# Three-layer graph network with edge sums by destination and node normalisation

A Trainium2 kernel in raw Bass, and a series of changes to it. Each change is traced through the code, then its result is given.

Each of the three layers streams 3125 edge tiles of 128 edges through a ring of four slots: the Pool queue gathers source rows, and the tensor engine multiplies each tile by the one-hot `hit` into `sum_ps`. The sums collect in `by_rank`; the tensor engine then transposes them in 14 groups of 7 blocks, the scalar engine copies each group into a staging buffer with two halves, and SP stores it into `sums[l]` in DRAM. Pool gathers the rows back in node order into `fetched`, and the vector engine builds `cat` from them for the node matmul and the normalisation. Engines are ordered only by explicit semaphores, many of them one per layer, and a DMA adds 16 when it completes. A setup phase before the layers computes ranks and places through matmuls into `stat_ps` and `out_ps`.

## The inputs

The reference program's inputs, by name, type and shape:

~~~text
x: float32 [12500, 64]
src: int32 [400000]
dst: int32 [400000]
edge_attr_32: float32 [400000, 32]
L0_gnn_u: float32 [16, 32]
L0_gnn_W1: float32 [192, 64]
L0_gnn_b1: float32 [64]
L0_gnn_W2: float32 [160, 64]
L0_gnn_b2: float32 [64]
L1_gnn_W1: float32 [64, 64]
L1_gnn_b1: float32 [64]
L1_gnn_We1: float32 [32, 64]
L1_gnn_be1: float32 [64]
L1_gnn_bias1: float32 [64]
L1_gnn_W2: float32 [64, 64]
L1_gnn_b2: float32 [64]
L1_gnn_We2: float32 [32, 64]
L1_gnn_be2: float32 [64]
L1_gnn_bias2: float32 [64]
L1_gnn_g1: float32 [64]
L1_gnn_beta1: float32 [64]
L1_gnn_g2: float32 [64]
L1_gnn_beta2: float32 [64]
~~~

## The kernel

This version passes the check below. Parts that the changes do not touch are left out, as marked.

~~~python
import concourse.bass as bass
from concourse import mybir
from contextlib import ExitStack
N, E, P, F, C, G = 12500, 400000, 128, 64, 32, 32
TILES = E // P
S = 5
STEPS = TILES // S
RING = 4
HEAD = 1 + RING
ITERS = (STEPS - HEAD) // RING
assert STEPS == HEAD + ITERS * RING
USES = [len(range(u, STEPS, RING)) for u in range(RING)]
NB = -(-N // P)
NPAD = NB * P
GB = 7
NG = NB // GB
GW = GB * F
REST = N - (NB - 1) * P
PARTS = 3
WIN = PARTS * F // 2
STACK = 3
SPAN = NPAD + P
W0 = F + C
CAT = F + C + 2
ROWS = 125
PER = TILES // ROWS
SCRATCH = 3 * PER * P
EPS = 1e-5
def build(nc, a, out):
    fp32, i32, bf16 = mybir.dt.float32, mybir.dt.int32, mybir.dt.bfloat16
    ALU, ACT, AX = mybir.AluOpType, mybir.ActivationFunctionType, mybir.AxisListType
    ctx = ExitStack()
    with ctx:
        def sb(name, shape, dt=fp32):
            return ctx.enter_context(nc.sbuf_tensor(name, shape, dt))
        def ps(name, shape):
            return ctx.enter_context(nc.psum_tensor(name, shape, fp32))
        def sem(name):
            return ctx.enter_context(nc.semaphore(name))
        def dram(name, shape, dt=fp32):
            return nc.dram_tensor(name, shape, dt).ap()
# ... lines 42 to 107 left out
        def part(n, parts=P):
            nonlocal at
            at += n
            return scratch[0:parts, at - n:at]
# ... lines 112 to 115 left out
        assert at <= NB * F and NB * F + TILES <= SCRATCH
        hit = sb("hit", [P, 2, S, P])
        summed_in = sb("summed_in", [P, 2, S, F])
        message = sb("message", [P, RING, S, W0])
        node_idx = sb("node_idx", [P, 2, GB], i32)
        fetched = sb("fetched", [P, 2, GB, W0])
        cat = sb("cat", [P, 2, GB, CAT])
        window_b = window.rearrange("p u s w -> p (u s w)").bitcast(bf16)\
            .rearrange("p (u s w) -> p u s w", u=RING, s=S)
        terms_b = by_rank[:, 0:NB * WIN].bitcast(bf16).rearrange("p (b w) -> p b w", b=NB)
        def within(of, at, n, parts=P):
            return of[:, :, :, :].rearrange("p u s w -> p (u s w)")[0:parts, at:at + n]
        cat_t = sb("cat_t", [CAT, 2, GB * P])
        y = within(message, 0, 2 * GW).rearrange("p (h q f) -> p h q f", h=2, q=GB)
        z = within(message, 2 * GW, 2 * GW).rearrange("p (h q f) -> p h q f", h=2, q=GB)
        m7 = sb("m7", [P, 5, GB])
        m14 = sb("m14", [P, 5, 2 * GB])
        mean = sb("mean", [P, F])
        var = sb("var", [P, F])
        dev = sb("dev", [P, F])
        gain = sb("gain", [P, F])
        pre_ps = ps("pre_ps", [P, 2, 512])
        sum_ps = ps("sum_ps", [P, 4, 512])
        turn_ps = sum_ps[:, 2:4, :]
        out_ps = ps("out_ps", [P, 512])
        stat_ps = ps("stat_ps", [P, 512])
        turn = turn_ps.rearrange("p h n -> p (h n)")
        stage = [of[:, 0:GB * W0].rearrange("p (q w) -> p q w", w=W0) for of in
                 (rows.rearrange("p u s f -> p (u s f)"), hit.rearrange("p h s e -> p (h s e)"))]
        pre_wide = pre_ps[:, :, :].rearrange("p h n -> p (h n)")
        weights_in = sem("weights_in")
        firsts_in = sem("firsts_in")
        dst_in = sem("dst_in")
        xt_in = [sem(f"xt_in{h}") for h in range(2)]
        xn_in = sem("xn_in")
        tile_rows_in = [sem(f"tile_rows_in{h}") for h in range(2)]
        b_out = [sem(f"b_out{h}") for h in range(2)]
        pad_out = sem("pad_out")
        ranked_out = sem("ranked_out")
        first_rank_out = sem("first_rank_out")
        ranks_in = sem("ranks_in")
        places_out = sem("places_out")
        consts = sem("consts")
        pool_step = sem("pool_step")
        dve_step = sem("dve_step")
        act_step = sem("act_step")
        hot = sem("hot")
# ... lines 163 to 229 left out
        class Count:
            def __init__(self, engine, own):
                self.engine, self.own, self.base, self.n = engine, own, 0, 0
            def note(self, ins):
                ins.then_inc(self.own, 1)
                self.n += 1
            def wait(self):
                self.engine.wait_ge(self.own, self.base + self.n)
            def link(self, ins):
                self.note(ins)
                self.wait()
        def loop(engine, times, body, count=None, per=None):
            start = count.n if count else 0
            body(0, True)
            if per is None:
                per = count.n - start if count else 0
            begin = count.n - per if count else 0
            with engine.Fori(1, times) as i:
                if count:
                    count.base, count.n = i * per + begin, 0
                body(i, False)
            if count:
                assert count.n == per, count.n
                count.base, count.n = 0, begin + times * per
        class Step:
            def __init__(self, i, j):
                self.i, self.j = i, j
                self.number, self.slot, self.turn = i * RING + j, j % RING, i + j // RING
                self.half = j % 2
                self.pair = self.slot - self.half
            def __add__(self, d):
                return Step(self.i, self.j + d)
            @property
            def opens_pair(self):
                return self.half == 0
            @property
            def both(self):
                return 1 if isinstance(self.number, int) and self.number == STEPS - 1 else 2
            @property
            def real(self):
                return not isinstance(self.number, int) or 0 <= self.number < STEPS
            def loads(self, l, each=16):
                return (self.turn + l * USES[self.slot]) * each + each
            def pair_loads(self, l=0):
                return (self.turn + l * USES[self.pair]) * 16 + 16
        def pipeline(engine, body, lead=0, lag=0):
            for n in range(-lead, HEAD):
                body(Step(0, n))
            tail = -(-lead // RING) or 1
            with engine.Fori(1, ITERS + 1 - tail) as i:
                for j in range(1, RING + 1):
                    body(Step(i, j))
            for n in range(STEPS - tail * RING, STEPS + lag):
                body(Step(0, n))
        def wait(engine, on, value):
            if not isinstance(value, int) or value > 0:
                engine.wait_ge(on, value)
        def column(table, k):
            return table[:, bass.ds(k, 1)]
        def over(row, shape, axis):
            return row.unsqueeze(axis).to_broadcast(shape)
        block = ctx.enter_context(nc.Block())
        def wait_for_table(engine, l):
            if l == 0:
                engine.wait_ge(b_out[1], 16 * NG // 2)
            else:
                engine.wait_ge(table_out[l - 1], 16 * (NG, NG // 2)[l - 1])
        def store_b(sp, g):
            sp.dma_start(source_table[0][g * GB * P:(g + 1) * GB * P, :].rearrange("(b p) f -> p b f", p=P),
                         b_rows[:, g % 2, :, :]).then_inc(b_out[g % 2], 16)
        def turned(g):
            to = (turn, pre_wide)[g % 2]
            return to[:, 0:GB * P].rearrange("p (q w) -> p q w", w=P)
        @block.sync
        def _(sp):
            rank_regs = [ctx.enter_context(sp.register(f"rank{s}")) for s in range(S)]
            sp.dma_start(tile_firsts[:, :], a["first_steps"].rearrange("(q c) -> q c", c=PER)).then_inc(firsts_in, 16)
            loads = [
                (w_ab[:, 0:F], a["L0_gnn_W1"][0:F, :]), (w_ab[:, F:2 * F], a["L0_gnn_W1"][F:2 * F, :]),
# ... lines 309 to 326 left out
            for to, of in loads:
                sp.dma_start(to, of).then_inc(weights_in, 16)
            assert len(loads) == N_WEIGHTS
            sp.dma_start(dst_i, a["dst_steps"].rearrange("(q c) e -> q (c e)", c=PER)).then_inc(dst_in, 16)
            sp.dma_start(tile_behind[:, :], a["behind_steps"].rearrange("(q c) -> q c", c=PER)).then_inc(dst_in, 16)
            for g in range(NG):
                h = g % 2
# ... lines 334 to 341 left out
            def load_index(m):
                sp.dma_start(index[:, m.slot:m.slot + m.both, :], a["src_steps"][bass.ds(m.number, m.both), :, :]
                             .rearrange("k p s -> p k s")).then_inc(index_in[m.slot], 16)
            for n in range(0, RING, 2):
                load_index(Step(0, n))
            sp.wait_ge(places_b_made, 1)
            sp.dma_start(place_rows.rearrange("(q c) e -> q (c e)", c=PER), places_b).then_inc(places_out, 16)
            sp.dma_start(ranked[NPAD:NPAD + P, :], cat[:, 0, 0:2, :].rearrange("p q w -> p (q w)")[:, 0:WIN]).then_inc(pad_out, 16)
            sp.wait_ge(first_known, 1)
# ... lines 351 to 353 left out
            sp.wait_ge(first_rank_out, 16)
            sp.wait_ge(places_kept, PER)
            sp.wait_ge(places_out, 16)
            sp.dma_start(tile_ranks, first_rank.rearrange("q c -> (q c)").unsqueeze(0)).then_inc(ranks_in, 16)
# ... lines 358 to 362 left out
            for l in range(3):
                if l:
                    wait_for_table(sp, l)
                def steps(at, l=l):
# ... lines 367 to 373 left out
                    if l == 0 and m.real:
                        wait(sp, pre_done, m.number - RING + 1)
                        sp.reg_load(rank_regs, tile_ranks[:, bass.ds(m.number * S, S)])
                        for s in range(S):
                            r = sp.snap(rank_regs[s], min_val=0, max_val=NPAD)
                            sp.dma_start(window[:, m.slot, s, :], ranked[bass.ds(r, P), :])\
                                .then_inc(window_in[m.slot], 16)
                        wait(sp, spread_made, m.number - RING + 1)
                        sp.dma_start(place_row[:, m.slot, :], place_rows[bass.ds(m.number * S, S), :]
                                     .rearrange("s e -> (s e)").partition_broadcast(P))\
                            .then_inc(place_row_in[m.slot], 16)
                    m = at + 4
                    if l == 0 and m.real and m.opens_pair:
                        wait(sp, pre_done, m.number - RING + 2)
                        sp.dma_start(eat[:, m.slot:m.slot + m.both, :, :],
                                     a["edge_t_steps"][bass.ds(m.number, m.both), :, :, :]
                                     .rearrange("k c n e -> c k n e")).then_inc(eat_in[m.slot], 16)
                    if l == 1 and m.real:
                        wait(sp, tile_summed[l], (m.number - RING + 1) * S)
                        sp.dma_start(message[:, m.slot, :, F:W0], a["edge_steps"][bass.ds(m.number, 1), :, :, :]
                                     .rearrange("k p s c -> (k p) s c")).then_inc(ea_in[m.slot], 16)
                pipeline(sp, steps, lead=6)
                for g in range(NG):
                    sp.wait_ge(rank_kept[l], g + 1)
                    sp.dma_start(sums[l][g * GB * P:(g + 1) * GB * P, :].rearrange("(b p) w -> p b w", p=P),
                                 stage[g % 2][:, :, 0:width[l]]).then_inc(sums_out[l][g % 2], 16)
                if l == 0:
                    for g in range(NG + 2):
                        if g < NG:
                            if g >= 2:
                                sp.wait_ge(node_out[0], g - 1)
                            sp.dma_start(xt[:, g % 2, :], a["x_t"][:, g * GB * P:(g + 1) * GB * P])\
                                .then_inc(xt2_in[g % 2], 16)
                        if g >= 2:
                            sp.wait_ge(x1_made, g - 1)
                            b0 = (g - 2) * GB
                            sp.dma_start(source_table[1][b0 * P:(b0 + GB) * P, :].rearrange("(b p) f -> p b f", p=P),
                                         xn[:, b0:b0 + GB, :]).then_inc(table_out[0], 16)
                if l == 1:
                    for g in range(NG // 2):
                        sp.wait_ge(conv_ready, g + 1)
                        b0 = g * 2 * GB
                        sp.dma_start(source_table[2][b0 * P:(b0 + 2 * GB) * P, :].rearrange("(b p) f -> p b f", p=P),
                                     conv[:, b0:b0 + 2 * GB, :]).then_inc(table_out[1], 16)
# ... lines 418 to 424 left out
            sp.wait_ge(out_done, 16 * (NG // 2 + 1))
        @block.gpsimd
        def _(pool):
            for m in (tri, ident, before, shift, wrap, ones):
                nc.gpsimd.memset(m[:, :], 0.0 if m in (ident, shift, wrap) else 1.0).then_inc(pool_step, 1)
            nc.gpsimd.memset(unreal[:, :], -1.0).then_inc(pool_step, 1)
            exact = dict(allow_small_or_imprecise_dtypes=True)
            nc.gpsimd.iota(along[:, :], pattern=[[1, P]], base=0, channel_multiplier=0, **exact).then_inc(consts, 1)
            nc.gpsimd.iota(node[:, :], pattern=[[P, NB]], base=0, channel_multiplier=1, **exact).then_inc(consts, 1)
            nc.gpsimd.iota(lane[:, :], pattern=[[1, 1]], base=0, channel_multiplier=1, **exact).then_inc(consts, 1)
            pool.wait_ge(pool_step, 7)
            for m, op, fill, base, ch, st in ((tri, ALU.is_ge, 0.0, 0, 1, -1), (ident, ALU.not_equal, 1.0, 0, 1, -1),
                                              (before, ALU.is_ge, 0.0, -1, -1, 1), (shift, ALU.not_equal, 1.0, -1, 1, -1),
                                              (wrap, ALU.not_equal, 1.0, P - 1, 1, -1),
                                              (unreal, ALU.is_ge, 0.0, -REST, 1, 0)):
                nc.gpsimd.affine_select(out=m[:, :], in_=m[:, :], compare_op=op, fill=fill, base=base,
                                        pattern=[[st, P]], channel_multiplier=ch).then_inc(consts, 1)
            pool.wait_ge(tile_known, 1)
            dst_rows = a["dst_rows"]
            for g in range(NG):
                if g >= 2:
                    pool.wait_ge(rows_compared, g - 1)
                for q in range(GB):
                    b = g * GB + q
                    nc.gpsimd.indirect_dma_start(
                        tile_rows[:, g % 2, q, :], None, dst_rows[:, :],
                        bass.IndirectOffsetOnAxis(ap=tile_of[:, b:b + 1], axis=0)).then_inc(tile_rows_in[g % 2], 16)
            pool.wait_ge(place_known, 1)
            pool.wait_ge(ab_kept, NG)
            pool.wait_ge(term_low, NG)
            for b in range(NB):
                nc.gpsimd.indirect_dma_start(
                    ranked[:, :], bass.IndirectOffsetOnAxis(ap=place[:, b:b + 1], axis=0),
                    terms[:, b, :], None).then_inc(ranked_out, 16)
            for h in range(2):
                pool.wait_ge(b_out[h], 16 * NG // 2)
            for l in range(3):
                def steps(at, l=l):
                    wait(pool, added if l == 0 else tile_summed[l],
                         (at.number - RING + 1) * (1 if l == 0 else S))
                    pool.wait_ge(index_in[at.pair], at.pair_loads(l))
                    pool.nop(nofuse=True)
                    for s in range(S):
                        to = message[:, at.slot, s, 0:F] if l == 1 else rows[:, at.slot, s, :]
                        nc.gpsimd.indirect_dma_start(
                            to, None, source_table[l][:, :],
                            bass.IndirectOffsetOnAxis(ap=index[:, at.slot, s:s + 1], axis=0))\
                            .then_inc(rows_in[l][at.slot], 16)
                pipeline(pool, steps)
                for g in range(NG):
                    h = g % 2
                    if g >= 2:
                        pool.wait_ge(cat_made[l], g - 1)
                    nc.gpsimd.tensor_copy(node_idx[:, h, :], rank_i[:, g * GB:(g + 1) * GB]).then_inc(idx_copied[l], 1)
                    pool.wait_ge(idx_copied[l], g + 1)
                    pool.wait_ge(sums_out[l][h], 16 * (g // 2 + 1))
                    pool.nop(nofuse=True)
                    for q in range(GB):
                        nc.gpsimd.indirect_dma_start(
                            fetched[:, h, q, 0:width[l]], None, sums[l][0:(g + 1) * GB * P, :],
                            bass.IndirectOffsetOnAxis(ap=node_idx[:, h, q:q + 1], axis=0))\
                            .then_inc(fetched_in[l][h], 16)
        @block.tensor
        def _(pe):
            mm = nc.tensor.matmul
            pe.wait_ge(hot, 1)
            for c in range(PER):
                last_mm = mm(stat_ps[:, 0:NB], oh_lo[:, c, :], oh_hi[:, c, :], start=(c == 0), stop=(c == PER - 1))
            last_mm.then_inc(counted, 1)
            pe.wait_ge(consts, N_CONSTS)
            pe.wait_ge(counts_kept, 1)
            mm(stat_ps[:, 128:128 + NB], before[:, :], t[0][:, :], start=True, stop=True)
            mm(stat_ps[:, 256:256 + NB], ones[:, :], t[0][:, :], start=True, stop=True).then_inc(prefixed, 1)
            pe.wait_ge(weights_in, 16 * N_WEIGHTS)
            pe.wait_ge(globals_ready, 1)
            for g in range(NG):
                h = g % 2
                to = (turn, pre_wide)[h]
                pe.wait_ge(xt_in[h], 16 * (g // 2 + 1))
                if g >= 2:
                    pe.wait_ge(ab_kept, g - 1)
                for q in range(GB):
                    xb = xt[:, h, q * P:(q + 1) * P]
                    mm(to[:, q * P:q * P + F], xb, w_ab[:, 0:F], start=True, stop=False)
                    mm(to[:, q * P:q * P + F], glob_b[:, :], w_glob[0][:, :], start=False, stop=True)
                    last_mm = mm(to[:, q * P + F:(q + 1) * P], xb, w_ab[:, F:2 * F], start=True, stop=True)
                last_mm.then_inc(ab_done, 1)
            pe.wait_ge(first_known, 1)
            mm(stat_ps[:, 0:NB], shift[:, :], first[:, 0:NB], start=True, stop=False)
            mm(stat_ps[:, 0:NB], wrap[:, :], first[:, 1:NB + 1], start=False, stop=True).then_inc(last_ps, 1)
            pe.wait_ge(some_known, 1)
            mm(stat_ps[:, 128:128 + NB], before[:, :], some[:, :], start=True, stop=True)
            mm(stat_ps[:, 256:256 + NB], ones[:, :], some[:, :], start=True, stop=True).then_inc(rank_ps, 1)
            pe.wait_ge(moves_known, 1)
            mm(out_ps[0:ROWS, 0:1], tri[0:ROWS, 0:ROWS], moves_upto[:, PER - 1:PER], start=True, stop=True)\
                .then_inc(row_moves_ps, 1)
            pe.wait_ge(places_known, 1)
            for c in range(PER):
                if c >= 2:
                    pe.wait_ge(places_kept, c - 1)
                elif c == 0:
                    pe.wait_ge(ab_kept, NG)
                nc.tensor.transpose(turn_ps[:, c % 2, 0:ROWS], starts[:, c * P:(c + 1) * P], ident[0:ROWS, 0:ROWS])\
                    .then_inc(places_turned, 1)
            def before_relu(m):
                pe.wait_ge(eat_in[m.pair], m.pair_loads())
                wait(pe, added, m.number - 1)
                pe.wait_ge(spread_made, m.number + 1)
                pe.wait_ge(window_in[m.slot], m.loads(0, 16 * S))
                for q in range(0, S, STACK):
                    n = min(STACK, S - q)
                    mm(pre_ps[:, m.half, q * F:(q + n) * F], eat[0:n * C, m.slot, q // STACK, :],
                       w_edge[0:n * C, 0:n * F], start=True, stop=False)
                    for s in range(q, q + n):
                        for c in range(PARTS):
                            one = mm(pre_ps[:, m.half, s * F:(s + 1) * F], spread[:, m.half, s, :],
                                     window_b[:, m.slot, s, c * F:(c + 1) * F], start=False,
                                     stop=(c == PARTS - 1 and s == q + n - 1))
                one.then_inc(pre_done, 1)
            for l in range(3):
                w = width[l]
                def steps(at, l=l, w=w):
                    if l == 0 and (at + 2).real:
# ... lines 548 to 557 left out
                    for s in range(S):
                        wait(pe, tile_added[l], at.number * S + (s - 3))
                        mm(sum_ps[0:w, (at.j * S + s) % 4, 0:P], (message if l < 2 else rows)[:, at.slot, s, 0:w],
                           hit[:, at.half, s, :], start=True, stop=True).then_inc(tile_summed[l], 1)
                pipeline(pe, steps, lead=2 if l == 0 else 0)
                pe.wait_ge(tile_added[l], TILES)
                for g in range(NG):
                    if g >= 2:
                        pe.wait_ge(rank_kept[l], g - 1)
                    for q in range(GB):
                        b0 = (g * GB + q) * P
                        one = nc.tensor.transpose(turned(g)[:, q, 0:w], by_rank[0:w, b0:b0 + P], ident[0:w, 0:w])
                    one.then_inc(rank_turned[l], 1)
                pe.wait_ge(rank_kept[l], NG)
                def groups(i, peeled, l=l):
                    for h in range(2):
                        g = i * 2 + h
                        pe.wait_ge(cat_made[l], g + 1)
                        if not (peeled and h == 0):
                            pe.wait_ge(cat_t_made[l], g)
                        for q in range(GB):
                            one = nc.tensor.transpose(turn[0:CAT, q * P:(q + 1) * P], cat[:, h, q, :], ident[:, :])
                        one.then_inc(cat_turned[l], 1)
                        if l and not (peeled and h == 0):
                            column_sums(g - 1, l, peeled and h == 1)
                        pe.wait_ge(cat_t_made[l], g + 1)
                        if not (peeled and h == 0):
                            pe.wait_ge(node_kept[l], g)
                        if l == 0:
                            pe.wait_ge(xt2_in[h], i * 16 + 16)
                        for q in range(GB):
                            to = out_ps[:, q * F:(q + 1) * F]
                            if l == 0:
                                mm(to, cat_t[0:F, h, q * P:(q + 1) * P], w_2a[:, :], start=True, stop=False)
                                mm(to, xt[:, h, q * P:(q + 1) * P], w_2x[:, :], start=False, stop=False)
                                one = mm(to, glob_b[:, :], w_glob[1][:, :], start=False, stop=True)
                            else:
                                one = mm(to, cat_t[:, h, q * P:(q + 1) * P], w_cat[l - 1][:, :], start=True, stop=True)
                        one.then_inc(node_out[l], 1)
                def column_sums(g, l, opens=False):
                    pe.wait_ge(node_kept[l], g + 1)
                    mm(stat_ps[:, 0:GW], ones[:, :], conv[:, bass.ds(g * GB, GB), :].rearrange("p q f -> p (q f)"),
                       start=opens, stop=False)
                loop(pe, NG // 2, groups)
                if l:
# ... lines 603 to 605 left out
                    pe.wait_ge(stat_used, l)
                    def square_sums(i, peeled, l=l):
                        for h in range(2):
                            pe.wait_ge(squared[l], i * 2 + h + 1)
                            mm(stat_ps[:, 0:GW], ones[:, :], z[:, h, :, :].rearrange("p q f -> p (q f)"),
                               start=(peeled and h == 0), stop=False).then_inc(square_used[l], 1)
                    loop(pe, NG // 2, square_sums)
                    mm(stat_ps[:, (GB - 1) * F:GW], unreal[:, :], z[:, 1, GB - 1, :], start=False, stop=True)\
                        .then_inc(stat_done, 1)
        @block.scalar
        def _(act):
            copy = nc.scalar.copy
            for g in range(NG):
                h = g % 2
                of = (turn, pre_wide)[h][:, 0:GB * P].rearrange("p (q w) -> p q w", w=P)
                act.wait_ge(ab_done, g + 1)
                if g >= 2:
                    act.wait_ge(term_low, g - 1)
                copy(y[:, h, :, :], of[:, :, 0:F])
                copy(terms_b[:, g * GB:(g + 1) * GB, 0:F], of[:, :, 0:F]).then_inc(term_high, 1)
                if g >= 2:
                    act.wait_ge(b_out[h], 16 * (g // 2))
                copy(b_rows[:, h, :, :], of[:, :, F:P]).then_inc(ab_kept, 1)
                act.wait_ge(term_rest, g + 1)
                copy(terms_b[:, g * GB:(g + 1) * GB, F:2 * F], y[:, h, :, :]).then_inc(term_mid, 1)
            for l in range(3):
                w = width[l]
                def steps(at):
                    act.wait_ge(added, at.number + 1)
                    wait(act, tile_summed[0], (at.number - RING + 1) * S)
                    nc.scalar.activation(message[:, at.slot, :, 0:F], summed_in[:, at.half, :, :], ACT.Relu)\
                        .then_inc(message_made, 1)
                if l == 0:
                    pipeline(act, steps)
                for g in range(NG):
                    act.wait_ge(rank_turned[l], g + 1)
                    if g >= 2:
                        act.wait_ge(sums_out[l][g % 2], 16 * (g // 2))
                    copy(stage[g % 2][:, :, 0:w], turned(g)[:, :, 0:w]).then_inc(rank_kept[l], 1)
                def groups(i, peeled, l=l):
                    for h in range(2):
                        g = i * 2 + h
                        act.wait_ge(cat_turned[l], g + 1)
                        if not peeled:
                            act.wait_ge(node_out[l], i * 2 + h - 1)
                        copy(cat_t[:, h, :], turn[0:CAT, 0:GB * P]).then_inc(cat_t_made[l], 1)
                        if l == 0 and not (peeled and h == 0):
                            root(g - 1)
                def root(g):
                    act.wait_ge(var_made, g + 1)
                    nc.scalar.activation(m7[:, 3, :], m7[:, 2, :], ACT.Sqrt, bias=eps[:, :], scale=1.0 / F)\
                        .then_inc(dev_made, 1)
                loop(act, NG // 2, groups)
                if l == 0:
                    root(NG - 1)
                if l:
                    def squares(i, peeled, l=l):
                        for h in range(2):
                            g = i * 2 + h
                            act.wait_ge(centred[l], g + 1)
                            if not peeled:
                                act.wait_ge(square_used[l], i * 2 + h - 1)
                            nc.scalar.activation(z[:, h, :, :], conv[:, bass.ds(g * GB, GB), :], ACT.Square)\
                                .then_inc(squared[l], 1)
                    loop(act, NG // 2, squares)
                    act.wait_ge(bn_var_made, l)
                    nc.scalar.activation(dev[:, :], var[:, :], ACT.Sqrt, bias=eps[:, :], scale=1.0 / N)\
                        .then_inc(bn_dev_made, 1)
            def last_roots(i, peeled):
                act.wait_ge(last_var_made, i + 1)
                nc.scalar.activation(m14[:, 3, :], m14[:, 2, :], ACT.Sqrt, bias=eps[:, :], scale=1.0 / F)\
                    .then_inc(last_dev_made, 1)
            loop(act, NG // 2, last_roots)
        @block.vector
        def _(dve):
            V = nc.vector
            count = Count(dve, dve_step)
            link = count.link
            def after_norm(src, centre, result, m, n, var_sem, dev_sem, done, g):
                wide = [P, n, F]
                link(V.tensor_reduce(m[:, 0, :], src, AX.X, ALU.add))
                link(V.tensor_scalar(m[:, 1, :], m[:, 0, :], 1.0 / F, None, ALU.mult))
                link(V.tensor_tensor(centre, src, over(m[:, 1, :], wide, 2), ALU.subtract))
                link(V.tensor_tensor(src, centre, centre, ALU.mult))
                V.tensor_reduce(m[:, 2, :], src, AX.X, ALU.add).then_inc(var_sem, 1)
                dve.wait_ge(dev_sem, g + 1)
                link(V.reciprocal(m[:, 4, :], m[:, 3, :]))
                V.tensor_tensor(result, centre, over(m[:, 4, :], wide, 2), ALU.mult).then_inc(done, 1)
            def prefix():
                link(V.tensor_copy(t[1][:, :], stat_ps[:, 256:256 + NB]))
                link(V.tensor_tensor_scan(t[2][:, :], ones[:, 0:NB], t[1][:, :], 0.0, ALU.mult, ALU.add))
                link(V.tensor_tensor(t[3][:, :], t[2][:, :], t[1][:, :], ALU.subtract))
                link(V.tensor_tensor(t[3][:, :], t[3][:, :], stat_ps[:, 128:128 + NB], ALU.add))
# ... lines 699 to 712 left out
            dve.wait_ge(counted, 1)
            V.tensor_copy(t[0][:, :], stat_ps[:, 0:NB]).then_inc(counts_kept, 1)
            dve.wait_ge(prefixed, 1)
            prefix()
# ... lines 717 to 729 left out
            link(V.tensor_tensor_scan(starts_upto, starts, starts, 0.0, ALU.add, ALU.max))
            V.tensor_tensor(s3, u3, over(u3[:, :, 0], [ROWS, PER, P], 2), ALU.subtract).then_inc(places_known, 1)
            dve.wait_ge(places_known, 1)
            V.tensor_copy(places_b, starts).then_inc(places_b_made, 1)
            link(V.tensor_tensor(moves[:, :], moves[:, :], s3[:, :, P - 1], ALU.add))
            V.tensor_tensor_scan(moves_upto[:, :], moves[:, :], moves[:, :], 0.0, ALU.add, ALU.max)\
                .then_inc(moves_known, 1)
            def compare(i, peeled):
                for h in range(2):
                    g = i * 2 + h
                    dve.wait_ge(term_high, g + 1)
                    mid = terms_b[:, bass.ds(g * GB, GB), F:2 * F]
                    V.tensor_tensor(y[:, h, :, :], y[:, h, :, :], terms_b[:, bass.ds(g * GB, GB), 0:F], ALU.subtract)\
                        .then_inc(term_rest, 1)
                    dve.wait_ge(term_mid, g + 1)
                    V.tensor_tensor(terms_b[:, bass.ds(g * GB, GB), 2 * F:3 * F], y[:, h, :, :], mid, ALU.subtract)\
                        .then_inc(term_low, 1)
                    dve.wait_ge(rows_compared, g)
                    dve.wait_ge(tile_rows_in[h], i * (16 * GB) + 16 * GB)
                    link(V.tensor_tensor(is_less, tile_rows[:, h, :, :],
                                         over(node[:, bass.ds(g * GB, GB)], [P, GB, P], 2), ALU.is_lt))
                    V.tensor_reduce(t[5][:, bass.ds(g * GB, GB)], is_less, AX.X, ALU.add).then_inc(rows_compared, 1)
            loop(dve, NG // 2, compare, count)
            dve.wait_ge(rows_compared, NG)
            V.scalar_tensor_tensor(first[:, 0:NB], t[4][:, :], float(P), t[5][:, :], ALU.mult, ALU.add)\
                .then_inc(first_known, 1)
            dve.wait_ge(last_ps, 1)
            link(V.tensor_copy(last[:, :], stat_ps[:, 0:NB]))
            link(V.tensor_tensor(degree[:, :], last[:, :], first[:, 0:NB], ALU.subtract))
            V.tensor_scalar(some[:, :], degree[:, :], 1.0, None, ALU.min).then_inc(some_known, 1)
            V.tensor_copy(edge_cat[:, :, C:C + 1], degree[:, :].unsqueeze(2))
            dve.wait_ge(rank_ps, 1)
            prefix()
            V.tensor_copy(rank_i[:, :], t[3][:, :])
            link(V.scalar_tensor_tensor(t[4][:, :], node[:, :], t[2][:, NB - 1:NB], t[3][:, :], ALU.add, ALU.subtract))
            link(V.tensor_tensor(t[5][:, :], t[3][:, :], t[4][:, :], ALU.subtract))
            link(V.tensor_tensor(t[5][:, :], t[5][:, :], some[:, :], ALU.mult))
            V.tensor_tensor(place[:, :], t[5][:, :], t[4][:, :], ALU.add).then_inc(place_known, 1)
            dve.wait_ge(row_moves_ps, 1)
            link(V.tensor_copy(row_moves[:, :], out_ps[0:ROWS, 0:1]))
            V.tensor_scalar(tile_rank[:, :], moves_upto[:, :], -1.0, row_moves[:, 0:1], ALU.mult, ALU.add)\
                .then_inc(tile_rank_known, 1)
            by_tile = edge_place[:, :].rearrange("p (q c) -> p c q", c=PER)
            for c in range(PER):
                dve.wait_ge(places_turned, c + 1)
                V.tensor_copy(by_tile[:, c, :], turn_ps[:, c % 2, 0:ROWS]).then_inc(places_kept, 1)
            add_regs = [ctx.enter_context(dve.register(f"add_rank{s}")) for s in range(S)]
            for l in range(3):
                w = width[l]
                if l == 0:
                    dve.wait_ge(ranked_out, 16 * NB)
                    dve.wait_ge(places_kept, PER)
                    dve.wait_ge(ranks_in, 16)
                V.memset(by_rank[:, :], 0.0).then_inc(by_rank_cleared, 1)
                def steps(at, l=l, w=w):
                    o, m = at + 3, at + 1
                    if at.real:
                        dve.reg_load(add_regs, tile_ranks[:, bass.ds(at.number * S, S)])
                    if l == 0 and o.real:
                        dve.wait_ge(place_row_in[o.slot], o.loads(0))
                        wait(dve, pre_done, o.number - 1)
                        V.tensor_scalar(spread[:, o.half, :, :].rearrange("p s e -> p (s e)"), place_row[:, o.slot, :],
                                        lane[:, 0:1], None, ALU.is_equal).then_inc(spread_made, 1)
                    if l == 0 and m.real:
                        dve.wait_ge(pre_done, m.number + 1)
# ... lines 795 to 817 left out
                def inputs_of(i, h, l):
                    g = i * 2 + h
                    blocks = bass.ds(g * GB, GB)
                    dve.wait_ge(fetched_in[l][h], i * (16 * GB) + 16 * GB)
                    mask = some[:, blocks]
                    if l == 0:
                        V.tensor_tensor(cat[:, h, :, 0:F], fetched[:, h, :, 0:F], over(mask, [P, GB, F], 2),
                                        ALU.mult).then_inc(cat_made[l], 1)
                    else:
                        if l == 1:
# ... lines 828 to 833 left out
                        V.tensor_tensor(cat[:, h, :, 0:F], cat[:, h, :, 0:F], (xn if l == 1 else conv)[:, blocks, :],
                                        ALU.add).then_inc(cat_made[l], 1)
                def outputs_of(i, h, l):
                    g = i * 2 + h
# ... lines 838 to 849 left out
                if l == 0:
                    dve.wait_ge(xn_in, 16)
                def groups(i, peeled, l=l):
                    for h in range(2):
                        if not peeled or h:
                            inputs_of(i, h, l)
                            if h:
                                outputs_of(i, 0, l)
                            else:
                                outputs_of(i - 1, 1, l)
                        else:
                            inputs_of(i, h, l)
                loop(dve, NG // 2, groups, count, per=(2 * 5, 2 * 2, 2)[l])
                outputs_of(NG // 2 - 1, 1, l)
                if l:
# ... lines 865 to 868 left out
                    link(V.tensor_scalar(mean[:, :], mean[:, :], 1.0 / N, None, ALU.mult))
                    def centre(i, peeled, l=l):
                        for h in range(2):
                            some_blocks = conv[:, bass.ds((i * 2 + h) * GB, GB), :]
                            V.tensor_tensor(some_blocks, some_blocks, over(mean[:, :], [P, GB, F], 1), ALU.subtract)\
                                .then_inc(centred[l], 1)
# ... lines 875 to 880 left out
                if l == 1:
                    def scale(i, peeled):
                        pair = conv[:, bass.ds(i * 2 * GB, 2 * GB), :]
                        link(V.tensor_tensor(pair, pair, over(gain[:, :], [P, 2 * GB, F], 1), ALU.mult))
                        V.tensor_tensor(pair, pair, over(rows_b[:, 2, :], [P, 2 * GB, F], 1), ALU.add)\
                            .then_inc(conv_ready, 1)
                    loop(dve, NG // 2, scale, count)
            def result(i, peeled):
                pair = bass.ds(i * 2 * GB, 2 * GB)
                yy, zz = (v[:, :, :, :].rearrange("p h q f -> p (h q) f") for v in (y, z))
                link(V.tensor_tensor(yy, conv[:, pair, :], over(gain[:, :], [P, 2 * GB, F], 1), ALU.mult))
                link(V.tensor_tensor(yy, yy, over(rows_b[:, 5, :], [P, 2 * GB, F], 1), ALU.add))
                link(V.tensor_tensor(yy, yy, xn[:, pair, :], ALU.add))
                after_norm(yy, zz, conv[:, pair, :], m14, 2 * GB, last_var_made, last_dev_made, final_made, i)
            loop(dve, NG // 2, result, count)
N_CONSTS = 9
N_WEIGHTS = 28
def kernel(**inputs):
# ... lines 899 to 916 left out
    handles = {n: nc.dram_tensor(f"in_{n}", v.shape, mybir.dt.from_np(v.dtype), kind="ExternalInput").ap()
               for n, v in arrays.items()}
    out = nc.dram_tensor("out", (N, F), mybir.dt.float32, kind="ExternalOutput").ap()
# ... lines 920 to 923 left out
~~~

## The check

Each version is built for the chip and then run in the instruction-level simulator with its race detector on. The run must end, and the outputs must be finite and agree with the reference within bounds. A version can fail by a data race (a PSUM bank conflict among them), a semaphore race, a deadlock, NaN or inf, wrong values, a read of memory that it has not written, or a refusal by the build. The simulator fills memory that was never written with NaN and refuses most reads of bytes that still belong to an earlier tile.

## Change 1, to the kernel above

~~~diff
--- before.py
+++ after.py
@@ -140,8 +140,6 @@
         out_ps = ps("out_ps", [P, 512])
         stat_ps = ps("stat_ps", [P, 512])
         turn = turn_ps.rearrange("p h n -> p (h n)")
-        stage = [of[:, 0:GB * W0].rearrange("p (q w) -> p q w", w=W0) for of in
-                 (rows.rearrange("p u s f -> p (u s f)"), hit.rearrange("p h s e -> p (h s e)"))]
         pre_wide = pre_ps[:, :, :].rearrange("p h n -> p (h n)")
         weights_in = sem("weights_in")
         firsts_in = sem("firsts_in")
@@ -396,7 +394,7 @@
                 for g in range(NG):
                     sp.wait_ge(rank_kept[l], g + 1)
                     sp.dma_start(sums[l][g * GB * P:(g + 1) * GB * P, :].rearrange("(b p) w -> p b w", p=P),
-                                 stage[g % 2][:, :, 0:width[l]]).then_inc(sums_out[l][g % 2], 16)
+                                 fetched[:, g % 2, :, 0:width[l]]).then_inc(sums_out[l][g % 2], 16)
                 if l == 0:
                     for g in range(NG + 2):
                         if g < NG:
@@ -471,19 +469,23 @@
                             bass.IndirectOffsetOnAxis(ap=index[:, at.slot, s:s + 1], axis=0))\
                             .then_inc(rows_in[l][at.slot], 16)
                 pipeline(pool, steps)
-                for g in range(NG):
-                    h = g % 2
-                    if g >= 2:
-                        pool.wait_ge(cat_made[l], g - 1)
-                    nc.gpsimd.tensor_copy(node_idx[:, h, :], rank_i[:, g * GB:(g + 1) * GB]).then_inc(idx_copied[l], 1)
-                    pool.wait_ge(idx_copied[l], g + 1)
-                    pool.wait_ge(sums_out[l][h], 16 * (g // 2 + 1))
-                    pool.nop(nofuse=True)
-                    for q in range(GB):
-                        nc.gpsimd.indirect_dma_start(
-                            fetched[:, h, q, 0:width[l]], None, sums[l][0:(g + 1) * GB * P, :],
-                            bass.IndirectOffsetOnAxis(ap=node_idx[:, h, q:q + 1], axis=0))\
-                            .then_inc(fetched_in[l][h], 16)
+                for h in range(2):
+                    pool.wait_ge(sums_out[l][h], 16 * NG // 2)
+                def groups(i, peeled, l=l):
+                    for h in range(2):
+                        g = i * 2 + h
+                        if not peeled:
+                            pool.wait_ge(cat_made[l], i * 2 + h - 1)
+                        nc.gpsimd.tensor_copy(node_idx[:, h, :], rank_i[:, bass.ds(g * GB, GB)])\
+                            .then_inc(idx_copied[l], 1)
+                        pool.wait_ge(idx_copied[l], g + 1)
+                        pool.nop(nofuse=True)
+                        for q in range(GB):
+                            nc.gpsimd.indirect_dma_start(
+                                fetched[:, h, q, 0:width[l]], None, sums[l][:, :],
+                                bass.IndirectOffsetOnAxis(ap=node_idx[:, h, q:q + 1], axis=0))\
+                                .then_inc(fetched_in[l][h], 16)
+                loop(pool, NG // 2, groups)
         @block.tensor
         def _(pe):
             mm = nc.tensor.matmul
@@ -516,7 +518,7 @@
             mm(stat_ps[:, 128:128 + NB], before[:, :], some[:, :], start=True, stop=True)
             mm(stat_ps[:, 256:256 + NB], ones[:, :], some[:, :], start=True, stop=True).then_inc(rank_ps, 1)
             pe.wait_ge(moves_known, 1)
-            mm(out_ps[0:ROWS, 0:1], tri[0:ROWS, 0:ROWS], moves_upto[:, PER - 1:PER], start=True, stop=True)\
+            mm(stat_ps[0:ROWS, 384:385], tri[0:ROWS, 0:ROWS], moves_upto[:, PER - 1:PER], start=True, stop=True)\
                 .then_inc(row_moves_ps, 1)
             pe.wait_ge(places_known, 1)
             for c in range(PER):
@@ -641,7 +643,7 @@
                     act.wait_ge(rank_turned[l], g + 1)
                     if g >= 2:
                         act.wait_ge(sums_out[l][g % 2], 16 * (g // 2))
-                    copy(stage[g % 2][:, :, 0:w], turned(g)[:, :, 0:w]).then_inc(rank_kept[l], 1)
+                    copy(fetched[:, g % 2, :, 0:w], turned(g)[:, :, 0:w]).then_inc(rank_kept[l], 1)
                 def groups(i, peeled, l=l):
                     for h in range(2):
                         g = i * 2 + h
@@ -766,7 +768,7 @@
             link(V.tensor_tensor(t[5][:, :], t[5][:, :], some[:, :], ALU.mult))
             V.tensor_tensor(place[:, :], t[5][:, :], t[4][:, :], ALU.add).then_inc(place_known, 1)
             dve.wait_ge(row_moves_ps, 1)
-            link(V.tensor_copy(row_moves[:, :], out_ps[0:ROWS, 0:1]))
+            link(V.tensor_copy(row_moves[:, :], stat_ps[0:ROWS, 384:385]))
             V.tensor_scalar(tile_rank[:, :], moves_upto[:, :], -1.0, row_moves[:, 0:1], ALU.mult, ALU.add)\
                 .then_inc(tile_rank_known, 1)
             by_tile = edge_place[:, :].rearrange("p (q c) -> p c q", c=PER)
~~~

The change stages the transposed sums in `fetched` instead of `stage`, rolls the gathers into a loop that starts after all of `sums[l]` is stored, and moves the row-moves product from `out_ps` to `stat_ps`. Two things are to be checked: whether every store has read `fetched` before a gather overwrites it, and whether the `stat_ps` matmul is ordered against the reads in `prefix()`.

SP sends 14 stores per layer, 7 from each half of `fetched`, and each adds 16 to `sums_out[l][g % 2]`. Pool passes `pool.wait_ge(sums_out[l][h], 16 * NG // 2)` at 112 = 7 × 16, for both halves, before its first gather. Every store has read `fetched` by then, so this place holds.

`stat_ps` is [128, 512] fp32, a single 2 KiB bank, so columns 128, 256 and 384 share it. The tensor engine raises `rank_ps` with the matmul into column 256, then waits for `moves_known`, which the vector engine raised before its `compare` loop and so before `some_known`. The matmul into `stat_ps[0:ROWS, 384:385]` follows at once. Meanwhile `dve.wait_ge(rank_ps, 1)` releases `prefix()`, whose first line reads `stat_ps[:, 256:256 + NB]`. The vector engine waits for `row_moves_ps` only after `prefix()`.

Partitions 0–124 and 0–127 meet in all four quadrants. The Trainium skill's page "PSUM — Partial Sum Buffer" says that two engines on one bank and quadrant collide even on disjoint columns. Read and matmul are unordered: a data race.

Verdict: it fails with a data race.

Result: the version failed with a data race.

~~~text
PsumBankConflict: PSUM bank conflict (core 0): DVE READ(stat_ps) and the earlier PE WRITE(stat_ps) both use PSUM bank 7, partitions 0-31, and nothing orders them: the earlier instruction is PE instruction #326 and engine DVE is only synchronized with PE instructions through #325. Two engines may not access one 2048-byte PSUM bank within the same 32-partition quadrant at the same time, reads included and whether or not their bytes overlap (here partitions 0-124 on PE and 0-127 on DVE): the bank is one single-ported RAM per partition and the hardware does not arbitrate. On trn2 the NEFF runs to completion and NRT reports TRAINIUM_NC_ERROR_TYPE_PSUM_COLLISION (NRT_EXEC_COMPLETED_WITH_ERR, code 1004), a colliding read can return corrupted data and a colliding Activation or DVE write is mostly dropped; measured for every pairing of a PE write, an Activation read or write and a DVE read or write in one block, clean across quadrants and across banks. Order the two with a semaphore wait, or put them on different banks. (neuron-cc's scheduler fences such pairs, in a pass concourse does not run; Tile serializes the accesses to each PSUM bank.)
[cut]
~~~

## Change 2, to the kernel above

~~~diff
--- before.py
+++ after.py
@@ -140,8 +140,6 @@
         out_ps = ps("out_ps", [P, 512])
         stat_ps = ps("stat_ps", [P, 512])
         turn = turn_ps.rearrange("p h n -> p (h n)")
-        stage = [of[:, 0:GB * W0].rearrange("p (q w) -> p q w", w=W0) for of in
-                 (rows.rearrange("p u s f -> p (u s f)"), hit.rearrange("p h s e -> p (h s e)"))]
         pre_wide = pre_ps[:, :, :].rearrange("p h n -> p (h n)")
         weights_in = sem("weights_in")
         firsts_in = sem("firsts_in")
@@ -396,7 +394,7 @@
                 for g in range(NG):
                     sp.wait_ge(rank_kept[l], g + 1)
                     sp.dma_start(sums[l][g * GB * P:(g + 1) * GB * P, :].rearrange("(b p) w -> p b w", p=P),
-                                 stage[g % 2][:, :, 0:width[l]]).then_inc(sums_out[l][g % 2], 16)
+                                 fetched[:, g % 2, :, 0:width[l]]).then_inc(sums_out[l][g % 2], 16)
                 if l == 0:
                     for g in range(NG + 2):
                         if g < NG:
@@ -471,19 +469,23 @@
                             bass.IndirectOffsetOnAxis(ap=index[:, at.slot, s:s + 1], axis=0))\
                             .then_inc(rows_in[l][at.slot], 16)
                 pipeline(pool, steps)
-                for g in range(NG):
-                    h = g % 2
-                    if g >= 2:
-                        pool.wait_ge(cat_made[l], g - 1)
-                    nc.gpsimd.tensor_copy(node_idx[:, h, :], rank_i[:, g * GB:(g + 1) * GB]).then_inc(idx_copied[l], 1)
-                    pool.wait_ge(idx_copied[l], g + 1)
-                    pool.wait_ge(sums_out[l][h], 16 * (g // 2 + 1))
-                    pool.nop(nofuse=True)
-                    for q in range(GB):
-                        nc.gpsimd.indirect_dma_start(
-                            fetched[:, h, q, 0:width[l]], None, sums[l][0:(g + 1) * GB * P, :],
-                            bass.IndirectOffsetOnAxis(ap=node_idx[:, h, q:q + 1], axis=0))\
-                            .then_inc(fetched_in[l][h], 16)
+                for h in range(2):
+                    pool.wait_ge(sums_out[l][h], 16 * NG // 2)
+                def groups(i, peeled, l=l):
+                    for h in range(2):
+                        g = i * 2 + h
+                        if not peeled:
+                            pool.wait_ge(cat_made[l], i * 2 + h - 1)
+                        nc.gpsimd.tensor_copy(node_idx[:, h, :], rank_i[:, bass.ds(g * GB, GB)])\
+                            .then_inc(idx_copied[l], 1)
+                        pool.wait_ge(idx_copied[l], g + 1)
+                        pool.nop(nofuse=True)
+                        for q in range(GB):
+                            nc.gpsimd.indirect_dma_start(
+                                fetched[:, h, q, 0:width[l]], None, sums[l][:, :],
+                                bass.IndirectOffsetOnAxis(ap=node_idx[:, h, q:q + 1], axis=0))\
+                                .then_inc(fetched_in[l][h], 16)
+                loop(pool, NG // 2, groups)
         @block.tensor
         def _(pe):
             mm = nc.tensor.matmul
@@ -641,7 +643,7 @@
                     act.wait_ge(rank_turned[l], g + 1)
                     if g >= 2:
                         act.wait_ge(sums_out[l][g % 2], 16 * (g // 2))
-                    copy(stage[g % 2][:, :, 0:w], turned(g)[:, :, 0:w]).then_inc(rank_kept[l], 1)
+                    copy(fetched[:, g % 2, :, 0:w], turned(g)[:, :, 0:w]).then_inc(rank_kept[l], 1)
                 def groups(i, peeled, l=l):
                     for h in range(2):
                         g = i * 2 + h
~~~

The change stages the transposed sums in `fetched` instead of `stage` and rolls the gathers into a loop that waits for all stores of `sums[l]` first. Two things are to be checked: whether the `sums_out` waits keep every gather behind the stores that read `fetched`, and whether the scalar engine's copies into `fetched` come after the vector engine's last reads of it in the previous layer.

The scalar engine writes group `g` into `fetched[:, g % 2, :, 0:w]` and raises `rank_kept[l]`; SP waits for `g + 1` and stores that half, adding 16 to `sums_out[l][g % 2]`. From group 2 on, the copy first waits for `16 * (g // 2)`, the half's earlier stores. Seven stores per half give 112, and Pool waits for 112 on both semaphores before `loop(pool, NG // 2, groups)`. The Trainium skill's page "DMA: Bandwidth & Descriptors" says that the full count means all data has landed, so every gather follows every store.

In the preceding layer `inputs_of` waits for `fetched_in[l][h]` up to 784 (7 groups × 7 gathers × 16) and closes with an instruction that raises `cat_made[l]`, 14 times in all. The tensor engine transposes `cat` after `pe.wait_ge(cat_made[l], g + 1)` and raises `cat_turned[l]`. The scalar engine's own `groups` waits for `cat_turned[l]` up to 14 before it reaches the next layer's copies. Those copies therefore follow the last gathers and the last reads.

Inside a layer, from group 2 on, group `g` waits for `cat_made[l]` at `i * 2 + h - 1`, which closes group `g - 2` of the same half.

Verdict: it passes the check.

Result: the version passed the check.

## Change 3, on top of change 2

~~~diff
--- before.py
+++ after.py
@@ -140,6 +140,8 @@
         out_ps = ps("out_ps", [P, 512])
         stat_ps = ps("stat_ps", [P, 512])
         turn = turn_ps.rearrange("p h n -> p (h n)")
+        stage = [of[:, 0:GB * W0].rearrange("p (q w) -> p q w", w=W0) for of in
+                 (rows.rearrange("p u s f -> p (u s f)"), hit.rearrange("p h s e -> p (h s e)"))]
         pre_wide = pre_ps[:, :, :].rearrange("p h n -> p (h n)")
         weights_in = sem("weights_in")
         firsts_in = sem("firsts_in")
@@ -394,7 +396,7 @@
                 for g in range(NG):
                     sp.wait_ge(rank_kept[l], g + 1)
                     sp.dma_start(sums[l][g * GB * P:(g + 1) * GB * P, :].rearrange("(b p) w -> p b w", p=P),
-                                 fetched[:, g % 2, :, 0:width[l]]).then_inc(sums_out[l][g % 2], 16)
+                                 stage[g % 2][:, :, 0:width[l]]).then_inc(sums_out[l][g % 2], 16)
                 if l == 0:
                     for g in range(NG + 2):
                         if g < NG:
@@ -643,7 +645,7 @@
                     act.wait_ge(rank_turned[l], g + 1)
                     if g >= 2:
                         act.wait_ge(sums_out[l][g % 2], 16 * (g // 2))
-                    copy(fetched[:, g % 2, :, 0:w], turned(g)[:, :, 0:w]).then_inc(rank_kept[l], 1)
+                    copy(stage[g % 2][:, :, 0:w], turned(g)[:, :, 0:w]).then_inc(rank_kept[l], 1)
                 def groups(i, peeled, l=l):
                     for h in range(2):
                         g = i * 2 + h
~~~

The change puts the staging of the transposed sums back into `stage`, over `rows` and `hit`, and keeps the rolled gather loop that waits for all stores. Two things are to be checked: whether the stores have read `stage` before the next layer writes `rows` and `hit`, and whether the loop's `cat_made` waits protect `fetched` and `node_idx` when a half is reused.

The 14 stores of a layer read `stage[0]`, over `rows`, and `stage[1]`, over `hit`, seven times each, and raise both `sums_out[l][h]` to 7 × 16 = 112. Pool waits for 112 on both before its gather loop, and its gathers into `rows` for a later layer come behind that wait in its program. The vector engine's `inputs_of` waits for `fetched_in[l][h]`, raised by gathers issued behind the same two waits. Whatever it writes in the next layer's `steps`, `hit` included, therefore follows all 14 stores.

Groups 0 and 1 are peeled, and `Fori(1, 7)` covers groups 2 to 13. Each such group `g` waits for `cat_made[l]` at `i * 2 + h - 1`, which is `g - 1`: `inputs_of` has closed group `g - 2` of the same half, after a `fetched_in` wait that counts all seven gathers. Both `fetched[:, h]` and `node_idx[:, h, :]` are then free. For the peeled pair of a later layer, the stores that Pool awaited follow scalar copies, which stand behind the preceding layer's `cat_turned[l]` at 14 and so behind its `cat_made[l]` at 14.

Verdict: it passes the check.

Result: the version passed the check.
